# A change to a kernel

A Trainium2 kernel in raw Bass. Each change is traced through the code before it is run; then its result is given, and at the end why.

## The inputs

From the reference program:

~~~python
kernel_name = 'mk_conv_attn_hybrid_d2_conv_nhwc128_r4_942bb1'
~~~

The reference program's inputs, by name, type and shape:

~~~text
x: float32 [16, 56, 56, 32]
L0_conv_norm1_g: float32 [32]
L0_conv_norm1_b: float32 [32]
L0_conv_qkv_w: float32 [96, 32]
L0_conv_qkv_b: float32 [96]
L0_conv_out_w: float32 [32, 32]
L0_conv_out_b: float32 [32]
L0_conv_pe_table: float32 [4, 169]
L0_conv_norm2_g: float32 [32]
L0_conv_norm2_b: float32 [32]
L0_conv_mlp_w1: float32 [128, 32]
L0_conv_mlp_b1: float32 [128]
L0_conv_mlp_w2: float32 [32, 128]
L0_conv_mlp_b2: float32 [32]
L1_attn_Wq: float32 [32, 32]
L1_attn_bq: float32 [32]
L1_attn_Wk: float32 [32, 32]
L1_attn_bk: float32 [32]
L1_attn_Wv: float32 [32, 32]
L1_attn_bv: float32 [32]
L1_ffn_gate_w: float32 [16, 32]
L1_ffn_gate_b: float32 [16]
L1_ffn_weight1: float32 [16, 33, 128]
L1_ffn_weight2: float32 [16, 129, 32]
~~~

## The kernel

This version passes the check below. Parts that the changes do not touch are left out, as marked.

~~~python
from contextlib import ExitStack
import numpy as np
import concourse.bass as bass
from concourse import mybir
F32 = mybir.dt.float32
F16 = mybir.dt.float16
ALU = mybir.AluOpType
ACT = mybir.ActivationFunctionType
AX_X = mybir.AxisListType.X
B, H, W, C = 16, 56, 56, 32
S = H * W
WS, SHIFT, NH = 7, 3, 4
HD = C // NH
HIDDEN = 4 * C
L = WS * WS
GB = 4
G = B // GB
NC = H // WS
CT = WS * W
NU = W // WS // 2
HALO = H + SHIFT
WIDE = W + SHIFT
CHUNKS = G * NC
SP = W // 2
PI = S // SP
T = 128
NT = -(-S // T)
TL = S - (NT - 1) * T
KN = 448
NK = S // KN
QC = 4 * T
NQ = -(-S // QC)
E, TOP, EH = 16, 8, 128
DEPTH = 8
# ... lines 35 to 45 stand in the diff
               ("head4", NH), ("even2", 2), ("blk8", PB), ("vmix", 128), ("one", 8), ("eps", 1)):
    CONST[_n] = (_at, _w)
    _at += _w
NCONST = _at
def shape_constants():
    p = np.arange(128)
    c = np.zeros((128, NCONST), np.float32)
    def put(name, value):
        at, w = CONST[name]
# ... lines 55 to 75 left out
def conv_attention_moe(nc, a, cst_d, out):
    ctx = ExitStack()
    with ctx:
# ... lines 79 to 81 left out
        def sem(name):
            return ctx.enter_context(nc.semaphore(name))
# ... lines 84 to 87 left out
        wp = sb("wp", [128, 4 * 128])
        w1t = sb("w1t", [128, HIDDEN])
        w1f = sb("w1f", [128, GB, HIDDEN])
        w2t = sb("w2t", [128, C])
        wsmall = sb("wsmall", [128, 5, GB, C])
        w1raw = sb("w1raw", [128, GB, C])
        w2raw = sb("w2raw", [C, HIDDEN])
        wrep = sb("wrep", [128, 5, C])
        wbd = sb("wbd", [128, 3, 128])
        wsum = sb("wsum", [128, GB])
        wgate = sb("wgate", [128, GB, E])
        pv = sb("pv", [128, 16])
        bv = sb("bv", [128, 17])
# ... lines 101 to 105 left out
        wvb = sb("wvb", [C + 1, C + 1])
        wvo = sb("wvo", [128, C + 1])
        gateb = sb("gateb", [128, 1])
        relb = sb("relb", [128, NH, L])
        relr = sb("relr", [128, NH, L])
        gn = sb("gn", [128, G, 4])
        bns = sb("bns", [128, NC, 6])
        mb = sb("mb", [128, 16])
        gnc = sb("gnc", [128, G])
# ... lines 115 to 120 left out
        at = [0]
        def carve(n, parts=128):
            v = arena[0:parts, at[0]:at[0] + n]
# ... lines 124 to 130 stand in the diff
        sd = carve(3 * CT).rearrange("p (k n) -> p k n", k=3)
        rs = carve(3 * CT).rearrange("p (k n) -> p k n", k=3)
        xn = carve(2 * CT).rearrange("p (i n) -> p i n", i=2)
        xn2 = carve(CT)
        qz = carve(2 * CT).rearrange("p (i n) -> p i n", i=2)
# ... lines 136 to 142 stand in the diff
        oc = carve(CT)
        gh = carve(GB * CT).rearrange("p (j n) -> p j n", j=GB)
# ... lines 145 to 158 stand in the diff
        w2b = carve(E, C)
        late_at = at[0]
        ua = carve(QC)
        rden = carve(8)
# ... lines 163 to 170 stand in the diff
        half = sb("half", [128, NT])
        at[0] = 0
        xft = arena[:, 0:3 * 2 * QC].rearrange("p (i g n) -> p i g n", i=3, g=2)
        mt = carve(NT * 128).rearrange("p (t n) -> p t n", t=NT)
        lg = [carve(S) for _ in range(2)]
        pooled = carve(E * B, C + 1).rearrange("p (e b) -> p e b", e=E)
        eh = carve(E * B)
        eo = carve(E * B, C)
        bdo = arena[:, 0:2 * PB * C].rearrange("p (o b c) -> p o b c", o=2, b=PB)
# ... lines 180 to 186 stand in the diff
        ps = ctx.enter_context(nc.psum_tensor("ps", [128, 8, 512], F32))
        def cv(name, parts=128, at_=0):
            o, w = CONST[name]
            return cst[at_:at_ + parts, o:o + w]
        G1, B1N, QB, KB, VB, OB, G2, B2N, M2B, M1B = range(10)
# ... lines 192 to 197 stand in the diff
        s_wt = sem("weights_transposed")
        s_wb = sem("bias_products")
# ... lines 200 to 206 stand in the diff
        conv = {n: sem("conv_" + n) for n in (
            "qk", "qz", "kz", "score", "vprod", "bias", "max", "sub", "exp", "sum", "rsum", "prob", "ptrans", "pcopy_a",
            "pcopy_b", "pcopy_c", "vcopy", "av", "oc", "hid", "gelu", "y", "t1", "rt", "stored")}
        ln = [{n: sem(f"norm{k + 1}_{n}") for n in ("center", "square", "var", "std", "rstd", "norm")} for k in range(3)]
        prep = {n: sem("prep_" + n) for n in ("load0", "load1", "proj", "hi", "lo", "xt", "xcopy", "rt", "rcopy", "ones", "stored_a", "stored_b")}
        att = {n: sem("attn_" + n) for n in (
            "load0", "load1", "score1", "ring", "maxall", "mrow", "score2", "exp",
            "av", "acopy", "out", "rden", "o", "tok", "sum", "mean", "diff", "square", "ss", "var", "rstd", "xf")}
        moe = {n: sem("moe_" + n) for n in (
# ... lines 216 to 218 left out
        VB_, PT_, XB, YB, ZB = 2, 3, 5, 6, 7
        x_d = a["x"].rearrange("b h w c -> b (h w) c")
        out_d = out.rearrange("b h w c -> b (h w) c")
        def col(v):
            return v.rearrange("(n o) -> n o", o=1)
        def image(g, row, rows):
            return ximg[:, g * HALO + row:g * HALO + row + rows, :]
        def on(n):
            return 0 <= n < CHUNKS
        def tile_rows(t):
            return T if t < NT - 1 else TL
        def chunk_tiles(c):
            return range(4 * c, min(4 * c + 4, NT))
        def chunk_cols(c):
            return min(QC, S - QC * c)
# ... lines 234 to 257 left out
        NTURN = len(turns)
# ... lines 259 to 274 left out
        PLACES = {(6, 3): (1, 3, 5), (6, 4): (0, 2, 4, 6), (7, 3): (1, 3, 5), (7, 4): (1, 3, 5, 7)}
        def jobs_at(k, place, last):
            first, n = jobs_until(k), jobs_until(k + 1) - jobs_until(k)
            at_ = PLACES[scores_of[k], n] if k < NTURN - 1 else (2,) * n
            return [(first + i, *jobs[first + i]) for i in range(n) if at_[i] == place and not (last and jobs[first + i][0])]
        MB = 4
# ... lines 281 to 288 left out
        SB, AVB = 3, 3
# ... lines 290 to 306 left out
        NX = -(-NT // 4)
        HALVES = (1, 0)
        MH = S // 2
# ... lines 310 to 316 stand in the diff
            count = [0]
            def load(dst, src):
# ... lines 319 to 329 stand in the diff
            load(wsmall[0:E, 4, 0, :], a["L1_ffn_gate_w"])
            load(w1raw[:, 0, :], a["L0_conv_mlp_w1"])
            load(w2raw[:, :], a["L0_conv_mlp_w2"])
            qkvb = a["L0_conv_qkv_b"]
# ... lines 334 to 342 stand in the diff
                load(wqkraw[C * j:C * (j + 1), 0, :], a["L1_attn_Wq"])
# ... lines 344 to 361 stand in the diff
                with sp.Fori(0, NC) as c:
                    it = g * NC + c
# ... lines 364 to 368 left out
            sp.wait_ge(conv["stored"], 32 * G * NC)
            def load_group(g):
                sp.dma_start(xgr[g % 2], xa_g[g]).then_inc(prep[f"load{g % 2}"], 16)
                sp.dma_start(rgr[g % 2], res_g[g]).then_inc(prep[f"load{g % 2}"], 16)
            qk_g = qk_d.rearrange("k (g p) n -> k g p n", g=G)
            qk_b = qk_d.rearrange("k (b p) n -> k b p n", b=B)
            load_group(0)
            load_group(1)
# ... lines 377 to 386 stand in the diff
                for a_, z, done in ((0, 4, "stored_a"), (4, NK, "stored_b")):
                    sp.wait_ge(prep["hi"], 2 * (NK * g + z))
                    sp.wait_ge(prep["lo"], 2 * (NK * g + z))
                    for k in range(4):
                        sp.dma_start(qk_g[k, g, :, KN * a_:KN * z], hl[:, k, KN * a_:KN * z]).then_inc(prep[done], 16)
                sp.wait_ge(prep["xt"], NK * (g + 1))
                sp.wait_ge(prep["rt"], NK * (g + 1))
                if g < G - 2:
                    load_group(g + 2)
                if g == G - 2:
                    sp.wait_ge(prep["stored_a"], 64)
                    sp.wait_ge(prep["stored_b"], 64)
                    sp.wait_ge(prep["xcopy"], NK)
# ... lines 400 to 403 left out
            sp.wait_ge(prep["stored_a"], 64 * G)
            sp.wait_ge(prep["stored_b"], 64 * G)
            sp.wait_ge(prep["xcopy"], NK * G)
            sp.dma_start(w1e, a["L1_ffn_weight1"].rearrange("e d h -> d e h")).then_inc(moe["weights"], 16)
            sp.dma_start(w2e, a["L1_ffn_weight2"][:, 0:EH, :].rearrange("e h o -> h e o")).then_inc(moe["weights"], 16)
            sp.dma_start(w2b, a["L1_ffn_weight2"][:, EH:EH + 1, :].rearrange("e h o -> (h o) e")).then_inc(moe["weights"], 16)
# ... lines 410 to 415 left out
            def store(dst, src):
                sp.dma_start(dst, src).then_inc(moe["stored"], 16)
                stores[0] += 1
            for o in range(2):
                runs = [(PB - 1, PB, PB)] if HALVES[o] else [(B - 1, 0, 1), (0, 1, PB - 1)]
                for c in range(NQ):
                    sp.wait_ge(moe["add"], NP2 * o + min(2 * c + 2, NP2))
# ... lines 423 to 430 left out
        def _(pool):
            pool.memset(relr[:, :, :], 0.0).then_inc(s_clear, 1)
            pool.memset(wvb[:, :], 0.0).then_inc(s_clear, 1)
# ... lines 434 to 440 stand in the diff
                                   .broadcast_to([113, GB * NH, L]), ALU.subtract).then_inc(conv["sub"], 1)
            def probabilities(u):
                i = u % 2
                pool.tensor_tensor(pr[0:113, i, :].rearrange("p (m k) -> p m k", k=64)[:, :, 0:L],
                                   ex[0:113, i, :].rearrange("p (m k) -> p m k", k=L),
                                   mx[0:113, 2 + i, :].rearrange("p (m o) -> p m o", o=1)
                                   .broadcast_to([113, GB * NH, L]), ALU.mult).then_inc(conv["prob"], 1)
            def residual(n):
                pool.tensor_tensor(rt[:, :], t1[:, :], xa[:, :], ALU.add).then_inc(conv["rt"], 1)
# ... lines 450 to 474 left out
            pool.wait_ge(conv["t1"], G * NC)
            pool.memset(xf[:, 0:NT - 1, :, C - 1:C], 1.0).then_inc(prep["ones"], 1)
            pool.wait_ge(prep["ones"], 1)
            pool.memset(xf[0:TL, NT - 1, :, C - 1:C], 1.0).then_inc(prep["ones"], 1)
# ... lines 479 to 493 left out
            def center_slot(b):
# ... lines 495 to 500 left out
                pool.tensor_tensor(lnq[:, :, :], lnc[:, :, :], lnc[:, :, :], ALU.mult).then_inc(att["square"], 1)
            def normalize_slot(b, p=None):
# ... lines 503 to 505 left out
                if p is not None:
                    pool.wait_ge(att[f"load{p}"], b * 56 + 112 - 56 * p)
                pool.wait_ge(s_pow, b + 1)
                pool.tensor_tensor(xf[:, :, bass.ds(k, 1), :].rearrange("p t o c -> p (t o) c"), lnc[:, :, :],
                                   per_tile(lnv[:, 4, :]), ALU.mult).then_inc(att["xf"], 1)
# ... lines 511 to 528 left out
            pool.wait_ge(att["var"], B + 1)
            pool.tensor_tensor(lnv[:, 4, :], lnv[:, 3, :], half[:, :], ALU.pow).then_inc(att["rstd"], 1)
# ... lines 531 to 551 stand in the diff
                       .then_inc(ln[0]["square"], 1)
                elif k == 1:
                    act.activation(sq[:, :], ps[:, XB, 0:CT], ACT.Square, bias=bv[:, BO:BO + 1]).then_inc(ln[1]["square"], 1)
                else:
                    act.activation(sq[:, :], ps[:, YB, 0:CT], ACT.Square).then_inc(ln[2]["square"], 1)
            def log_of(k):
                act.activation(sd[:, k, :], ps[:, ZB, 0:CT], ACT.Ln, bias=cv("eps")[:, 0:1]).then_inc(ln[k]["std"], 1)
            def rstd(k):
                act.activation(rs[:, k, :], sd[:, k, :], ACT.Exp, scale=-0.5).then_inc(ln[k]["rstd"], 1)
            def log_and_exp():
                act.preload_act_table_set("natural_log_exp_and_others")
            def exponentials(u):
                act.activation(ex[0:113, u % 2, :], sc[0:113, u % 2, :], ACT.Exp).then_inc(conv["exp"], 1)
# ... lines 565 to 572 left out
            def weighted_copy(u):
                at_ = 4 * C * 2 + 2 * L * (u % 2)
# ... lines 575 to 577 left out
            def queries(n):
                for i in range(2):
                    last = act.activation(qz[:, i, :], ps[:, YB, 0:CT], ACT.Identity, bias=bv[:, BQM + i:BQM + i + 1],
                                          scale=bv[:, SQM + i:SQM + i + 1])
                last.then_inc(conv["qz"], 1)
# ... lines 583 to 589 stand in the diff
                    weighted_copy(1)
                if on(k):
# ... lines 592 to 605 left out
                if on(k):
                    act.wait_ge(ln[2]["center"], k + 1)
# ... lines 608 to 617 left out
                if on(k + 1):
                    act.wait_ge(ln[1]["center"], k + 2)
# ... lines 620 to 693 left out
            def image_steps(b, p, first=False, last=False):
                for k in range(NTURN):
                    for x in turns[k]:
                        if x >= DEPTH or not first:
                            act.wait_ge(att["av"], b * NSTEP + x - DEPTH + 1)
                        for w_, m, rows, n, _ in units[x]:
                            w = place_of(w_, last)
                            act.wait_ge(att["score2"], b * (NUNIT - NQ) + score_no(w_))
                            act.activation(pk[0:rows, x % DEPTH, QC * m:QC * m + n], ps[0:rows, w % SB, 0:n], ACT.Exp,
                                           scale=float(C) ** -0.5).then_inc(att["exp"], 1)
# ... lines 704 to 728 left out
            def logits_copy(o, n):
                f = o * NX + n
                act.wait_ge(moe["logit"], f + 1)
                act.activation(lg[o][:, QC * n:QC * n + chunk_cols(n)], ps[:, f % 3, 0:chunk_cols(n)], ACT.Identity,
                               bias=gateb[:, 0:1]).then_inc(moe["logitc"], 1)
# ... lines 734 to 758 left out
            def expert_gelu():
                act.wait_ge(moe["hid"], 1)
                act.activation(eh[:, :], ps[:, 4, 0:E * B], ACT.Gelu).then_inc(moe["gelu"], 1)
# ... lines 762 to 784 left out
        def _(dve):
            steps = [0]
            def step(ins, wait=True):
                steps[0] += 1
                ins.then_inc(s_vec, 1)
                if wait:
                    dve.wait_ge(s_vec, steps[0])
# ... lines 792 to 826 stand in the diff
                dve.tensor_tensor(wbd[:, i, :].rearrange("p (j c) -> p j c", j=GB), bcast(wrep[:, i, :], GB), mask("blk4", C),
                                  ALU.mult)
            dve.tensor_tensor(wp[:, 256:384].rearrange("p (j c) -> p j c", j=GB), bcast(wrep[:, 3, :], GB), mask("blk4", C),
                              ALU.mult)
            dve.tensor_tensor(wgate[:, :, :], bcast(wrep[:, 4, 0:E], GB), mask("blk4", E), ALU.mult)
# ... lines 832 to 840 left out
            dve.tensor_reduce(wsum[:, :], wo, AX_X, ALU.add)
            step(dve.memset(wvb[C:C + 1, C:C + 1], 1.0))
            dve.scalar_tensor_tensor(wo, wsum[:, :].rearrange("p (j o) -> p j o", o=1).broadcast_to([128, GB, C]),
                                     -1.0 / C, wo, ALU.mult, ALU.add)
            dve.tensor_scalar(wp[:, 384:512], wbd[:, 2, :], pv[:, G1:G1 + 1], None, ALU.mult)
# ... lines 846 to 868 stand in the diff
                                  ps[0:113, 0:2, 0:2 * NH * L].rearrange("p b (j n) -> p b j n", j=2),
                                  relb[0:113, :, :].rearrange("p (b j h) k -> p b j (h k)", b=1, j=1)
                                  .broadcast_to([113, 2, 2, NH * L]), ALU.add).then_inc(conv["bias"], 1)
# ... lines 872 to 875 left out
            def sums(u):
# ... lines 877 to 881 left out
                dve.reciprocal(mx[0:113, 2 + i, :], mx[0:113, 2 + i, :]).then_inc(conv["rsum"], 1)
# ... lines 883 to 886 left out
            def values_copy(u):
                dve.tensor_tensor(vs[0:113, u % 2, :].rearrange("p (m a c) -> p m a c", a=2, c=C),
# ... lines 889 to 891 left out
                                  .broadcast_to([113, 2 * GB, 2, C]), ALU.mult).then_inc(conv["vcopy"], 1)
            def normalize(n, k):
                if k == 0:
                    dve.scalar_tensor_tensor(xn[:, n % 2, :], ps[:, YB, 0:CT], gnc[:, n // NC:n // NC + 1], rs[:, 0, :], ALU.add,
                                             ALU.mult).then_inc(ln[0]["norm"], 1)
# ... lines 897 to 899 left out
                else:
                    dve.tensor_tensor(xa[:, :], ps[:, YB, 0:CT], rs[:, 2, :], ALU.mult).then_inc(ln[2]["norm"], 1)
# ... lines 902 to 912 left out
            for k in range(-2, CHUNKS):
# ... lines 914 to 952 left out
                if on(k + 2):
# ... lines 954 to 957 left out
                    dve.wait_ge(conv["bias"], 4 * k + 11)
# ... lines 959 to 966 left out
                if on(k + 2):
# ... lines 968 to 970 left out
                    dve.wait_ge(conv["bias"], 4 * k + 12)
# ... lines 972 to 974 left out
            def low_part(g, n, i):
                j = 4 * (NK * g + n) + 2 * i
                dve.wait_ge(prep["hi"], 2 * (NK * g + n) + i + 1)
                if g:
                    dve.wait_ge(prep["stored_a" if n < 4 else "stored_b"], 64 * g)
                dve.scalar_tensor_tensor(hl[:, 2 * i + 1, KN * n:KN * n + KN], ps[:, j % 8, 0:KN], bqk[:, i:i + 1],
                                         hl[:, 2 * i, KN * n:KN * n + KN], ALU.add, ALU.subtract).then_inc(prep["lo"], 1)
            def residual_copy(g, n):
                j = 4 * (NK * g + n) + 3
                k, rows = len(chunk_tiles(n)), tile_rows(4 * n)
                dve.wait_ge(prep["rt"], NK * g + n + 1)
                src = ps[0:rows, j % 8, 0:128 * k].rearrange("p (t b c) -> p b t c", b=GB, c=C)
# ... lines 987 to 989 left out
                else:
                    dve.tensor_copy(tok[0:rows, GB * g + 1:B, 4 * n:4 * n + k, :], src[:, 0:GB - 1])
                    dve.tensor_copy(tok[0:rows, 0:1, 4 * n:4 * n + k, :], src[:, GB - 1:GB]).then_inc(prep["rcopy"], 1)
            for g in range(G):
                for n in range(NK):
                    low_part(g, n, 0)
# ... lines 996 to 1001 stand in the diff
                mine = pair_units(u)
                t, k, at_ = mine[0] // NK, len(mine), MB + 2 * (j % 2)
                rows = tile_rows(t)
                assert tile_rows(mine[-1] // NK) == rows
# ... lines 1006 to 1009 left out
                if u == last_pair(c):
                    k, rows = len(chunk_tiles(c)), tile_rows(4 * c)
                    dve.wait_ge(att["ring"], done)
                    at_ = 4 * ((NQ * p + c) % 2)
# ... lines 1014 to 1016 left out
            def weighted(b, p, c):
# ... lines 1018 to 1023 left out
                dve.reciprocal(rden[0:rows, 0:k], o4[:, :, C]).then_inc(att["rden"], 1)
                dve.wait_ge(att["rden"], b * NQ + c + 1)
                rd = rden[0:rows, 0:k].rearrange("p (t o) -> p t o", o=1).broadcast_to([rows, k, C])
                dve.tensor_tensor(oa[0:rows, i, 0:k, :], o4[:, :, 0:C], rd, ALU.mult).then_inc(att["o"], 1)
            def sum_slot(b):
# ... lines 1029 to 1033 left out
                dve.tensor_reduce(lnv[:, 0, :], tb, AX_X, ALU.add).then_inc(att["sum"], 1)
            def mean_slot(b):
                dve.wait_ge(att["sum"], b + 1)
                dve.tensor_scalar(lnv[:, 1, :], lnv[:, 0, :], 1.0 / C, None, ALU.mult).then_inc(att["mean"], 1)
            def square_sum(b):
                dve.wait_ge(att["square"], b + 1)
                dve.tensor_reduce(lnv[:, 2, :], lnq[:, :, :], AX_X, ALU.add).then_inc(att["ss"], 1)
# ... lines 1041 to 1115 left out
            def add_tiles(o, j):
# ... lines 1117 to 1120 left out
                dve.tensor_tensor(v, v, ps[0:rows, (NP2 * o + j) % 4, 0:PB * C * n].rearrange("p (t b c) -> p b t c", b=PB, c=C), ALU.add)\
                   .then_inc(moe["add"], 1)
# ... lines 1123 to 1142 left out
                    add_tiles(o, j)
        @block.tensor
        def _(pe):
# ... lines 1146 to 1178 stand in the diff
                for i in range(2):
                    for hf in range(2):
# ... lines 1181 to 1213 left out
            def out_projection(n):
                pe.matmul(ps[:, XB, 0:CT], wp[:, 256:384], oc[:, :], start=True, stop=True).then_inc(ln[1]["center"], 1)
# ... lines 1216 to 1235 left out
            for k in range(-3, CHUNKS):
# ... lines 1237 to 1291 left out
                if on(k + 2):
                    pe.wait_ge(conv["bias"], 4 * k + 11)
# ... lines 1294 to 1319 left out
            def produce(b, p, u, j, done):
                if not (isinstance(done, int) and done <= 0):
                    pe.wait_ge(att["ring"], done)
                if u == 0:
# ... lines 1324 to 1331 stand in the diff
                pe.wait_ge(att["maxall"], b * NQ + c + 1)
                if not (isinstance(done, int) and done <= 0):
                    pe.wait_ge(att["exp"], done)
                for t in chunk_tiles(c):
                    rows, i = tile_rows(t), t % 4
                    at_ = 4 * ((NQ * p + c) % 2) + i
# ... lines 1338 to 1340 left out
            def second_scores(b, p, x, i, last_image):
# ... lines 1342 to 1344 left out
                               1 if isinstance(b, int) and b == 0 else b * NUNIT + 2 + row_unit[NQ] - NUNIT)
                w, m, _, _, mine = units[x][i]
                bank, done = turn(place_of(w, last_image), 1 if isinstance(b, int) and b == 0 else NUNIT, SB)
# ... lines 1348 to 1356 stand in the diff
                c, tiles, _ = steps2[x]
                n = chunk_cols(c)
# ... lines 1359 to 1364 left out
                for i, (t, at_) in enumerate(tiles):
                    parts = 4 if t == NT - 1 and full else 2 if alone else 1
                    w = n // parts
                    for h in range(parts):
                        g = h if parts == 4 else 2 * i + h if parts == 2 else (2 * (turn_of.index(x) % 2) + i if full else t % 4)
                        last = pe.matmul(ps[C * g:C * (g + 1), AVB, w * h:w * h + w], vf[p][:, t, :],
                                         pk[:, x % DEPTH, at_ + w * h:at_ + w * h + w],
                                         start=(t < 4), stop=(t >= NT - 4), skip_group_check=True)
                last.then_inc(att["av"], 1)
# ... lines 1374 to 1381 stand in the diff
                for k in range(NTURN):
                    mine = [(x, i) for x in turns[k] for i in range(len(units[x]))]
# ... lines 1384 to 1392 left out
                    for i, x in enumerate(turns[k - 1]):
# ... lines 1394 to 1397 left out
                        if i == 0 and k in row_turn and not (last and row_turn[k] == NQ):
                            c = row_turn[k]
                            bank, done = turn(row_unit[c], 1 if isinstance(b, int) and b == 0 else NUNIT, SB)
# ... lines 1401 to 1558 left out
~~~

## The check

Each version is built for the chip and then run in the instruction-level simulator with its race detector on. The run must end, and the outputs must be finite and agree with the reference within bounds. A version can fail by a data race, a semaphore race, a deadlock, NaN or inf, wrong values, a read of memory that it has not written, or a refusal by the build. The simulator fills memory that was never written with NaN and refuses most reads of bytes that still belong to an earlier tile. The race detector takes semaphore waits and drains, with what follows from them, as order. Queue order serves between TensorE's matmuls and transposes, except in the row-tile case below; on another engine it does not order a compute instruction's write after an earlier compute instruction's read, whatever the distance. It also counts as data races, when nothing orders them, two engines on one PSUM bank and 32-partition quadrant, reads included; two matmuls from different row tiles of one tiling mode into one bank and quadrant; and two Pool instructions in which different Q7 cores both read or both write the same 16 partitions, the cores being counted from each operand's start partition. A wait on an engine's compute instruction covers its earlier compute instructions. Most reads of SBUF or PSUM bytes last written under another tensor's name are refused, padding included.

## Change 1, to the kernel above

~~~diff
--- before.py
+++ after.py
@@ -35,11 +35,13 @@
 PB = 8
 NEG = -3.0e38
 FP = NK * NT
-VS_GN = 2 * G
-VS_REP = VS_GN + 3
-VS_FOLD = VS_REP + 4
-VS_BV = VS_FOLD + 1
-VS_STAGE0 = VS_BV + 2
+VS_AGGR = (1, 4, 10, 13)
+VS_REP = 2
+VS_FOLD = 8
+VS_BV = 11
+VS_CG = 14
+VS_STAGE0 = 16
+XN = 4
 CONST = {}
 _at = 0
 for _n, _w in (("ident", 128), ("negident", 128), ("center", 128), ("mean", 128), ("vhead", 2 * C), ("blk4", GB),
@@ -124,7 +126,7 @@
             at[0] += n
             assert at[0] <= ARENA
             return v
-        xin = carve(GB * SP * C, PI).rearrange("p (b n c) -> p b n c", b=GB, c=C)
+        xin = carve(2 * GB * SP * C, PI).rearrange("p (i b n c) -> p i b n c", i=2, b=GB, c=C)
         xin2 = carve(2 * GB * SP * C, PI).rearrange("p (i n b c) -> p i n b c", i=2, b=GB, c=C)
         at[0] = 0
         sq = carve(CT)
@@ -136,7 +138,6 @@
         kz = carve(NH * CT).rearrange("p (h n) -> p h n", h=NH)
         sc = carve(2 * GB * NH * L).rearrange("p (i n) -> p i n", i=2)
         ex = carve(2 * GB * NH * L).rearrange("p (i n) -> p i n", i=2)
-        pr = carve(2 * GB * NH * 64).rearrange("p (i n) -> p i n", i=2)
         mx = carve(4 * GB * NH).rearrange("p (i n) -> p i n", i=4)
         pt = carve(2 * 8 * 113).rearrange("p (i n) -> p i n", i=2)
         vs = carve(2 * GB * 128).rearrange("p (i n) -> p i n", i=2)
@@ -145,14 +146,18 @@
         t1 = carve(CT)
         xa = carve(CT)
         rt = carve(CT)
+        assert at[0] >= 4 * GB * SP * C
+        pr = carve(2 * GB * NH * 64).rearrange("p (i n) -> p i n", i=2)
         cg = carve(G * 128).rearrange("p (g n) -> p g n", g=G)
         at[0] = 0
-        xgr = [carve(S) for _ in range(2)]
+        PAD = NT * T - S
+        xpad = [carve(S + PAD // 2) for _ in range(2)]
+        xgr = [v[:, 0:S] for v in xpad]
         rgr = [carve(S) for _ in range(2)]
         hl = carve(4 * S // 2).bitcast(F16).rearrange("p (k n) -> p k n", k=4)
-        q2 = [xgr[i][:, 0:S // 2].bitcast(F16) for i in range(2)]
-        k2 = [xgr[i][:, S // 2:S].bitcast(F16) for i in range(2)]
-        at[0] = 2 * S
+        q2 = [xpad[i][:, 0:(S + PAD) // 2].bitcast(F16) for i in range(2)]
+        k2 = [xpad[i][:, S // 2:S + PAD // 2].bitcast(F16) for i in range(2)]
+        at[0] = 2 * S + PAD
         pk = carve(DEPTH * 2 * QC).rearrange("p (i n) -> p i n", i=DEPTH)
         w1e = carve(E * EH, C + 1).rearrange("p (e h) -> p e h", e=E)
         w2e = carve(E * C).rearrange("p (e c) -> p e c", e=E)
@@ -163,8 +168,8 @@
         oa = carve(2 * 4 * C).rearrange("p (i t c) -> p i t c", i=2, t=4)
         lnc = carve(NT * C).rearrange("p (t c) -> p t c", t=NT)
         lnv = carve(5 * NT).rearrange("p (i t) -> p i t", i=5)
-        assert at[0] <= 6 * S
-        at[0] = 6 * S
+        assert at[0] <= 6 * S + PAD
+        at[0] = 6 * S + PAD
         lnq = carve(NT * C).rearrange("p (t c) -> p t c", t=NT)
         vf = [carve(NT * C).rearrange("p (t n) -> p t n", t=NT) for _ in range(2)]
         mxp = carve(2 * (FP + 1)).rearrange("p (i n) -> p i n", i=2)
@@ -180,7 +185,7 @@
         m8 = carve(16).rearrange("p (i n) -> p i n", i=2)
         st = carve(8).rearrange("p (i n) -> p i n", i=2)
         mk = [carve(S), lg[0]]
-        assert at[0] <= 2 * S + DEPTH * 2 * QC
+        assert at[0] <= 2 * S + PAD + DEPTH * 2 * QC
         at[0] = late_at
         pe_ = carve(S)
         assert NT * 128 <= 2 * S
@@ -192,6 +197,7 @@
         BK, BV, BO, B1, BKH, BQM, SQM = 0, 1, 2, 3, 4, 8, 12
         s_cst = sem("constants_loaded")
         s_w = sem("weights_loaded")
+        s_v = sem("vectors_loaded")
         s_bias = sem("relative_bias_loaded")
         s_clear = sem("cleared")
         s_vec = sem("setup_vector_steps")
@@ -200,7 +206,10 @@
         s_xin = sem("input_loaded")
         s_xt = sem("input_transposed")
         s_xorder = sem("input_ordered")
-        s_xe = sem("input_evacuated")
+        s_xs = sem("input_statistics")
+        s_xc = sem("input_copied_scalar")
+        s_xd = sem("input_copied_vector")
+        s_xh = sem("input_halo")
         s_gsd = sem("groupnorm_std")
         s_clear2 = sem("attention_cleared")
         s_pow = sem("pow_steps")
@@ -310,7 +319,7 @@
         NP2 = -(-NT // 2)
         def half_slot(o, b):
             return PB * HALVES[o] + b
-        weights = 5 + 2 + 9 + GB - 1 + 1 + 4 * GB + 2 + PB
+        weights = 5 + 2 + GB - 1 + 1 + 4 * GB + 2 + PB
         @block.sync
         def _(sp):
             sp.dma_start(cst[:, :], cst_d).then_inc(s_cst, 16)
@@ -319,11 +328,12 @@
                 sp.dma_start(dst, src).then_inc(s_w, 16)
                 count[0] += 1
             def load_input(g):
-                if g:
-                    sp.wait_ge(s_xorder, g)
-                sp.dma_start(xin.rearrange("p b n c -> p b (n c)"), x_d[GB * g:GB * (g + 1)].rearrange("b (p n) c -> p b (n c)", p=PI))\
-                  .then_inc(s_xin, 16)
+                if g >= 2:
+                    sp.wait_ge(s_xorder, g - 1)
+                sp.dma_start(xin[:, g % 2].rearrange("p b n c -> p b (n c)"),
+                             x_d[GB * g:GB * (g + 1)].rearrange("b (p n) c -> p b (n c)", p=PI)).then_inc(s_xin, 16)
             load_input(0)
+            load_input(1)
             for i in range(3):
                 load(wsmall[0:C, i, 0, :], a["L0_conv_qkv_w"][C * i:C * (i + 1), :])
             load(wsmall[0:C, 3, 0, :], a["L0_conv_out_w"])
@@ -334,9 +344,7 @@
             for k, v in ((G1, a["L0_conv_norm1_g"]), (B1N, a["L0_conv_norm1_b"]), (QB, qkvb[0:C]), (KB, qkvb[C:2 * C]),
                          (VB, qkvb[2 * C:3 * C]), (OB, a["L0_conv_out_b"]), (G2, a["L0_conv_norm2_g"]),
                          (B2N, a["L0_conv_norm2_b"]), (M2B, a["L0_conv_mlp_b2"])):
-                load(pv[0:C, k:k + 1], col(v))
-            load_input(1)
-            vectors = count[0]
+                sp.dma_start(pv[0:C, k:k + 1], col(v)).then_inc(s_v, 16)
             load(pv[:, M1B:M1B + 1], col(a["L0_conv_mlp_b1"]))
             sp.wait_ge(s_clear, 2)
             for j in range(GB):
@@ -344,18 +352,18 @@
                 load(wqkraw[C * j:C * (j + 1), 1, :], a["L1_attn_Wk"])
                 load(bqk[C * j:C * (j + 1), 0:1], col(a["L1_attn_bq"]))
                 load(bqk[C * j:C * (j + 1), 1:2], col(a["L1_attn_bk"]))
-            load_input(2)
             load(wvb[0:C, 0:C], a["L1_attn_Wv"])
             load(wvb[C:C + 1, 0:C], a["L1_attn_bv"].rearrange("(o n) -> o n", o=1))
             for b in range(PB):
                 load(gateb[E * b:E * (b + 1), :], col(a["L1_ffn_gate_b"]))
-            sp.wait_ge(s_w, 16 * vectors)
+            sp.wait_ge(s_v, 16 * 9)
             for j in range(1, GB):
                 load(pv[C * j:C * (j + 1), 0:M1B], pv[0:C, 0:M1B])
             assert count[0] == weights
-            load_input(3)
+            load_input(2)
             sp.wait_ge(s_bias, 16 * L)
             sp.dma_start(relr[64:64 + L, :, :], relr[0:L, :, :]).then_inc(s_bias, 16)
+            load_input(3)
             xa_g = xa_d.rearrange("(g p) n -> g p n", g=G)
             res_g = res_d.rearrange("(g p) n -> g p n", g=G)
             with sp.Fori(0, G) as g:
@@ -377,10 +385,10 @@
             def load_image(b, p, first=False):
                 for k, rows in ((0, 0), (1, C), (0, 2 * C)):
                     src = qk_b[k, b] if isinstance(b, int) else qk_b[k, bass.ds(b, 1)].rearrange("o p n -> (o p) n")
-                    sp.dma_start(q2[p][rows:rows + C, :], src).then_inc(att[f"load{p}"], 16)
+                    sp.dma_start(q2[p][rows:rows + C, 0:S], src).then_inc(att[f"load{p}"], 16)
                 for k, rows in ((2, 0), (2, C), (3, 2 * C)):
                     src = qk_b[k, b] if isinstance(b, int) else qk_b[k, bass.ds(b, 1)].rearrange("o p n -> (o p) n")
-                    sp.dma_start(k2[p][rows:rows + C, :], src).then_inc(att[f"load{p}"], 16)
+                    sp.dma_start(k2[p][rows:rows + C, 0:S], src).then_inc(att[f"load{p}"], 16)
                 v = xf[:, :, b, :] if isinstance(b, int) else xf[:, :, bass.ds(b, 1), :].rearrange("p t o c -> p (t o) c")
                 sp.dma_start(vf[p], v).then_inc(att[f"load{p}"], 16)
             for g in range(G):
@@ -434,7 +442,15 @@
             pool.memset(half[:, :], -0.5).then_inc(s_clear, 1)
             pool.memset(tok[:, 0, :, :], 0.0).then_inc(s_clear, 1)
             pool.memset(tok[:, 1:B, NT - 1, :], 0.0).then_inc(s_clear, 1)
-            pool.wait_ge(s_clear, 5)
+            pool.memset(pr[:, :, :], 0.0).then_inc(s_clear, 1)
+            pool.wait_ge(s_clear, 6)
+            for g in range(G):
+                img = image(g, 0, HALO)
+                pool.wait_ge(s_xc, XN * (g + 1))
+                pool.wait_ge(s_xd, (NK - XN) * (g + 1))
+                pool.tensor_copy(img[:, 0:SHIFT, SHIFT:], img[:, H:HALO, SHIFT:])
+                pool.tensor_copy(img[:, 0:SHIFT, 0:SHIFT], img[:, H:HALO, W:WIDE])
+                pool.tensor_copy(img[:, SHIFT:, 0:SHIFT], img[:, SHIFT:, W:WIDE]).then_inc(s_xh, 1)
             def subtract(u):
                 s3 = sc[0:113, u % 2, :].rearrange("p (m k) -> p m k", k=L)
                 pool.tensor_tensor(s3, s3, mx[0:113, u % 2, :].rearrange("p (m o) -> p m o", o=1)
@@ -531,21 +547,38 @@
         @block.scalar
         def _(act):
             tab = a["L0_conv_pe_table"].rearrange("h (y x) -> h y x", x=2 * WS - 1)
-            act.wait_ge(s_clear, 2)
+            act.preload_act_table_set("natural_log_exp_and_others")
+            act.wait_ge(s_clear, 1)
             for qy in range(WS):
-                if qy < G:
-                    g = qy
-                    act.wait_ge(s_xin, 16 * (g + 1))
-                    if g >= 2:
-                        act.wait_ge(s_xt, NK * (g - 1))
-                    act.activation(xin2[:, g % 2], xin.rearrange("p b n c -> p n b c"), ACT.Copy).then_inc(s_xorder, 1)
                 for qx in range(WS):
                     p = WS * qy + qx
                     act.dma_start(relr[p:p + 1, :, :].rearrange("p h (y x) -> p h y x", x=WS),
                                   tab[:, qy:qy + WS, qx:qx + WS].rearrange("h y (o x) -> o h y x", o=1))\
                        .then_inc(s_bias, 16)
-            act.wait_ge(s_vec, VS_GN)
-            act.activation(gn[:, :, 2], gn[:, :, 1], ACT.Sqrt, bias=cv("eps")[:, 0:1]).then_inc(s_gsd, 1)
+            def order_input(g):
+                act.wait_ge(s_xin, 16 * (g + 1))
+                if g >= 2:
+                    act.wait_ge(s_xt, NK * (g - 1))
+                act.activation(xin2[:, g % 2], xin[:, g % 2].rearrange("p b n c -> p n b c"), ACT.Copy).then_inc(s_xorder, 1)
+            def copy_input(g):
+                img = image(g, 0, HALO)
+                for n in range(XN):
+                    act.wait_ge(s_xt, NK * g + n + 1)
+                    act.activation(img[:, SHIFT:, SHIFT:].rearrange("p r (h j) -> p j r h", j=SP)[:, 4 * n:4 * n + 4],
+                                   ps[:, n, 0:KN].rearrange("p (j r h) -> p j r h", j=4, h=2), ACT.Copy).then_inc(s_xc, 1)
+            def group_deviation(g):
+                act.wait_ge(s_vec, VS_AGGR[g])
+                act.activation(gn[:, g, 2:3], gn[:, g, 1:2], ACT.Ln, bias=cv("eps")[:, 0:1]).then_inc(s_gsd, 1)
+                act.wait_ge(s_gsd, 2 * g + 1)
+                act.activation(gn[:, g, 3:4], gn[:, g, 2:3], ACT.Exp, scale=-0.5).then_inc(s_gsd, 1)
+            act.wait_ge(s_cst, 16)
+            order_input(0)
+            order_input(1)
+            for g in range(G):
+                copy_input(g)
+                if g + 2 < G:
+                    order_input(g + 2)
+                group_deviation(g)
             def square(n, k):
                 if k == 0:
                     act.activation(sq[:, :], ps[:, YB, 0:CT], ACT.Square, bias=gnc[:, n // NC:n // NC + 1])\
@@ -583,7 +616,6 @@
             def gelu(j):
                 act.activation(gh[:, j, :], ps[:, (XB, YB, XB, YB)[j], 0:CT], ACT.Gelu, bias=bv[:, B1:B1 + 1])\
                    .then_inc(conv["gelu"], 1)
-            log_and_exp()
             for k in range(-3, CHUNKS):
                 if on(k + 1):
                     act.wait_ge(conv["av"], 4 * k + 6)
@@ -792,35 +824,34 @@
             def bcast(v, n):
                 return v.rearrange("p (o c) -> p o c", o=1).broadcast_to([v.shape[0], n, v.shape[1]])
             dve.wait_ge(s_cst, 16)
-            for g in range(G):
+            def input_group(g):
                 img = image(g, 0, HALO)
                 for n in range(NK):
                     dve.wait_ge(s_xt, NK * g + n + 1)
-                    dve.bn_stats(bns[:, n, :], ps[:, n, 0:KN])
-                    dve.tensor_copy(img[:, SHIFT:, SHIFT:].rearrange("p r (h j) -> p j r h", j=SP)[:, 4 * n:4 * n + 4],
-                                    ps[:, n, 0:KN].rearrange("p (j r h) -> p j r h", j=4, h=2)).then_inc(s_xe, 1)
-                dve.wait_ge(s_xe, NK * (g + 1))
-                dve.tensor_copy(img[:, 0:SHIFT, SHIFT:], img[:, H:HALO, SHIFT:])
-                dve.tensor_copy(img[:, 0:SHIFT, 0:SHIFT], img[:, H:HALO, W:WIDE])
-                step(dve.tensor_copy(img[:, SHIFT:, 0:SHIFT], img[:, SHIFT:, W:WIDE]))
+                    dve.bn_stats(bns[:, n, :], ps[:, n, 0:KN]).then_inc(s_xs, 1)
+                    if n >= XN:
+                        dve.tensor_copy(img[:, SHIFT:, SHIFT:].rearrange("p r (h j) -> p j r h", j=SP)[:, 4 * n:4 * n + 4],
+                                        ps[:, n, 0:KN].rearrange("p (j r h) -> p j r h", j=4, h=2)).then_inc(s_xd, 1)
+                dve.wait_ge(s_xs, NK * (g + 1))
                 step(dve.bn_aggr(gn[:, g, 0:2], bns[:, 0:NK, :].rearrange("p c s -> p (c s)")))
-            assert steps[0] == VS_GN
-            dve.wait_ge(s_gsd, 1)
-            step(dve.reciprocal(gn[:, :, 3], gn[:, :, 2]))
-            for g in range(G):
-                last = dve.tensor_scalar(cg[:, g, :], cv("center"), gn[:, g, 3:4], None, ALU.mult)
-            step(last)
+                assert steps[0] == VS_AGGR[g]
+            def center_weights(g):
+                dve.wait_ge(s_gsd, 2 * g + 2)
+                step(dve.tensor_scalar(cg[:, g, :], cv("center"), gn[:, g, 3:4], None, ALU.mult))
+            input_group(0)
             dve.wait_ge(s_w, 16 * weights)
             for i in range(4):
                 dve.tensor_copy(wsmall[0:C, i, 1:GB, :], bcast(wsmall[0:C, i, 0, :], GB - 1))
             dve.tensor_copy(wsmall[0:E, 4, 1:GB, :], bcast(wsmall[0:E, 4, 0, :], GB - 1))
             step(dve.tensor_copy(w1raw[:, 1:GB, :], bcast(w1raw[:, 0, :], GB - 1)))
             assert steps[0] == VS_REP
+            center_weights(0)
+            input_group(1)
             dve.wait_ge(s_wt, 1)
-            dve.tensor_copy(wrep[:, 0:4, :], ps[:, 4, 0:128].rearrange("p (i c) -> p i c", i=4))
-            dve.tensor_copy(wrep[:, 4, 0:E], ps[:, 4, 128:128 + E])
-            dve.tensor_copy(w1t[:, :], ps[:, 5, 0:128])
-            step(dve.tensor_copy(w2t[:, :], ps[:, 6, 0:C]))
+            dve.tensor_copy(wrep[:, 0:4, :], ps[:, ZB, 0:128].rearrange("p (i c) -> p i c", i=4))
+            dve.tensor_copy(wrep[:, 4, 0:E], ps[:, ZB, 128:128 + E])
+            dve.tensor_copy(w1t[:, :], ps[:, ZB, 144:272])
+            step(dve.tensor_copy(w2t[:, :], ps[:, ZB, 272:304]))
             def mask(name, n):
                 return cv(name).rearrange("p (j o) -> p j o", o=1).broadcast_to([128, GB, n])
             for i in range(3):
@@ -846,23 +877,27 @@
             step(dve.tensor_scalar(wp[:, 0:256], wbd[:, 0:2, :].rearrange("p i c -> p (i c)"), pv[:, G1:G1 + 1], None,
                                    ALU.mult))
             assert steps[0] == VS_FOLD
+            center_weights(1)
+            input_group(2)
             dve.wait_ge(s_wb, 1)
-            dve.tensor_scalar(bv[:, 16:17], ps[:, 4, 0:1], pv[:, QB:QB + 1], float(HD) ** -0.5, ALU.add, ALU.mult)
+            dve.tensor_scalar(bv[:, 16:17], ps[:, ZB, 304:305], pv[:, QB:QB + 1], float(HD) ** -0.5, ALU.add, ALU.mult)
             dve.tensor_scalar(bv[:, SQM:SQM + 2], cv("even2"), float(HD) ** -0.5, None, ALU.mult)
-            dve.tensor_scalar(bv[:, BK:BK + 1], ps[:, 4, 1:2], pv[:, KB:KB + 1], None, ALU.add)
-            dve.tensor_scalar(bv[:, B1:B1 + 1], ps[:, 5, 0:1], pv[:, M1B:M1B + 1], None, ALU.add)
-            step(dve.tensor_scalar(bv[:, BV:BV + 1], ps[:, 4, 2:3], pv[:, VB:VB + 1], None, ALU.add))
+            dve.tensor_scalar(bv[:, BK:BK + 1], ps[:, ZB, 305:306], pv[:, KB:KB + 1], None, ALU.add)
+            dve.tensor_scalar(bv[:, B1:B1 + 1], ps[:, ZB, 307:308], pv[:, M1B:M1B + 1], None, ALU.add)
+            step(dve.tensor_scalar(bv[:, BV:BV + 1], ps[:, ZB, 306:307], pv[:, VB:VB + 1], None, ALU.add))
             assert steps[0] == VS_BV
+            center_weights(2)
+            input_group(3)
+            center_weights(3)
+            assert steps[0] == VS_CG
             dve.tensor_scalar(bv[:, BQM:BQM + 2], cv("even2"), bv[:, 16:17], None, ALU.mult)
             dve.tensor_scalar(bv[:, BKH:BKH + NH], cv("head4"), bv[:, BK:BK + 1], None, ALU.mult)
             dve.wait_ge(s_wb, 2)
-            dve.tensor_copy(wvo[:, :], ps[:, 5, 8:9 + C])
-            dve.tensor_scalar(gnc[:, :], ps[:, 6, 0:G], -1.0, None, ALU.mult)
-            step(dve.tensor_copy(bv[:, BO:BO + 1], ps[:, 4, 3:4]))
+            dve.tensor_copy(wvo[:, :], ps[:, ZB, 320:321 + C])
+            dve.tensor_scalar(gnc[:, :], ps[:, ZB, 360:360 + G], -1.0, None, ALU.mult)
+            step(dve.tensor_copy(bv[:, BO:BO + 1], ps[:, ZB, 356:357]))
             dve.wait_ge(s_bias, 16 * (L + 1))
-            dve.tensor_copy(relb[:, :, :], relr[:, :, ::-1])
-            dve.memset(pr[:, :, :], 0.0)
-            step(dve.memset(ps[:, 0:VB_ + 1, :], 0.0))
+            step(dve.tensor_copy(relb[:, :, :], relr[:, :, ::-1]))
             assert steps[0] == VS_STAGE0
             def bias(u):
                 dve.tensor_tensor(sc[0:113, u % 2, :].rearrange("p (b j n) -> p b j n", b=2, j=2),
@@ -996,6 +1031,7 @@
                     low_part(g, n, 1)
                     residual_copy(g, n)
             for p in range(2):
+                dve.memset(k2[p][0:96, S:S + PAD], 0.0)
                 last = dve.memset(k2[p][96:97, :], 1.0)
             last.then_inc(s_clear2, 1)
             def consume(b, p, u, j, done):
@@ -1146,33 +1182,43 @@
             def ident(n):
                 return cv("ident", n)[:, 0:n]
             pe.wait_ge(s_cst, 16)
-            for g in range(G):
+            def transpose_input(g):
                 pe.wait_ge(s_xorder, g + 1)
                 for n in range(NK):
                     if g:
-                        pe.wait_ge(s_xe, NK * (g - 1) + n + 1)
+                        pe.wait_ge(s_xs, NK * (g - 1) + n + 1)
+                        if n < XN:
+                            pe.wait_ge(s_xc, XN * (g - 1) + n + 1)
+                        else:
+                            pe.wait_ge(s_xd, (NK - XN) * (g - 1) + n - XN + 1)
                     for j in range(4):
                         k = 4 * n + j
                         last = pe.transpose(ps[:, n, PI * j:PI * (j + 1)], xin2[:, g % 2, k].rearrange("p b c -> p (b c)"), ident(PI))
                     last.then_inc(s_xt, 1)
+            transpose_input(0)
+            transpose_input(1)
             pe.wait_ge(s_vec, VS_REP)
             for i in range(4):
-                pe.transpose(ps[:, 4, C * i:C * (i + 1)], wsmall[0:C, i, :, :].rearrange("p j c -> p (j c)"), ident(C))
-            pe.transpose(ps[:, 4, 128:128 + E], wsmall[0:E, 4, :, :].rearrange("p j c -> p (j c)"), ident(E))
-            pe.transpose(ps[:, 5, 0:128], w1raw[:, :, :].rearrange("p j c -> p (j c)"), ident(128))
-            pe.transpose(ps[:, 6, 0:C], w2raw[:, :], ident(C)).then_inc(s_wt, 1)
+                pe.transpose(ps[:, ZB, C * i:C * (i + 1)], wsmall[0:C, i, :, :].rearrange("p j c -> p (j c)"), ident(C))
+            pe.transpose(ps[:, ZB, 128:128 + E], wsmall[0:E, 4, :, :].rearrange("p j c -> p (j c)"), ident(E))
+            pe.transpose(ps[:, ZB, 144:272], w1raw[:, :, :].rearrange("p j c -> p (j c)"), ident(128))
+            pe.transpose(ps[:, ZB, 272:304], w2raw[:, :], ident(C)).then_inc(s_wt, 1)
+            transpose_input(2)
             pe.wait_ge(s_vec, VS_FOLD)
             for i in range(3):
-                pe.matmul(ps[:, 4, i:i + 1], wbd[:, i, :], pv[:, B1N:B1N + 1], start=True, stop=True)
-            pe.matmul(ps[:, 5, 0:1], w1t[0:C, :], pv[0:C, B2N:B2N + 1], start=True, stop=True).then_inc(s_wb, 1)
+                pe.matmul(ps[:, ZB, 304 + i:305 + i], wbd[:, i, :], pv[:, B1N:B1N + 1], start=True, stop=True)
+            pe.matmul(ps[:, ZB, 307:308], w1t[0:C, :], pv[0:C, B2N:B2N + 1], start=True, stop=True).then_inc(s_wb, 1)
+            transpose_input(3)
             pe.wait_ge(s_vec, VS_BV)
-            pe.matmul(ps[:, 5, 8:9 + C], cv("vmix", C + 1), wvb[:, :], start=True, stop=True)
+            pe.matmul(ps[:, ZB, 320:321 + C], cv("vmix", C + 1), wvb[:, :], start=True, stop=True)
+            pe.wait_ge(s_vec, VS_CG)
             for g in range(G):
-                pe.matmul(ps[:, 6, g:g + 1], cg[:, g, :], gn[:, g, 0:1], start=True, stop=True)
-            pe.matmul(ps[:, 4, 3:4], wp[:, 256:384], bv[:, BV:BV + 1], start=True, stop=False)
-            pe.matmul(ps[:, 4, 3:4], cv("center"), pv[:, OB:OB + 1], start=False, stop=True).then_inc(s_wb, 1)
+                pe.matmul(ps[:, ZB, 360 + g:361 + g], cg[:, g, :], gn[:, g, 0:1], start=True, stop=True)
+            pe.matmul(ps[:, ZB, 356:357], wp[:, 256:384], bv[:, BV:BV + 1], start=True, stop=False)
+            pe.matmul(ps[:, ZB, 356:357], cv("center"), pv[:, OB:OB + 1], start=False, stop=True).then_inc(s_wb, 1)
             pe.wait_ge(s_vec, VS_STAGE0)
             pe.wait_ge(s_clear, 5)
+            pe.wait_ge(s_xh, G)
             def variance(k):
                 pe.matmul(ps[:, ZB, 0:CT], cv("mean"), sq[:, :], start=True, stop=True).then_inc(ln[k]["var"], 1)
             def scores(u):
@@ -1324,8 +1370,7 @@
                     pe.wait_ge(att[f"load{p}"], b * 56 + 112 - 56 * p)
                 for n in pair_units(u):
                     t, m = n // NK, n % NK
-                    rows = tile_rows(t)
-                    last = pe.matmul(ps[0:rows, MB + 2 * (j % 2) + n % 2, 0:KN], q2[p][0:96, T * t:T * t + rows],
+                    last = pe.matmul(ps[:, MB + 2 * (j % 2) + n % 2, 0:KN], q2[p][0:96, T * t:T * t + T],
                                      k2[p][0:96, KN * m:KN * m + KN], start=True, stop=True)
                 last.then_inc(att["score1"], 1)
             def max_row(b, p, c, w, done=0):
@@ -1348,9 +1393,7 @@
                 if not (isinstance(b, int) and 1 + b * NUNIT + done <= 0):
                     pe.wait_ge(att["exp"], 1 + b * NUNIT + done)
                 for t, at_ in mine:
-                    rows = tile_rows(t)
-                    last = pe.matmul(ps[0:rows, bank, at_ % QC:at_ % QC + chunk_cols(c)],
-                                     k2[p][0:97, T * t:T * t + rows], q2[p][0:97, QC * c:QC * c + chunk_cols(c)],
+                    last = pe.matmul(ps[:, bank, at_ % QC:at_ % QC + chunk_cols(c)], k2[p][0:97, T * t:T * t + T], q2[p][0:97, QC * c:QC * c + chunk_cols(c)],
                                      start=True, stop=True)
                 last.then_inc(att["score2"], 1)
             def key_sums(b, p, x, last_image=False):
@@ -1374,8 +1417,8 @@
             def out_values(b, c):
                 pe.wait_ge(att["acopy"], b * NQ + c + 1)
                 for q in chunk_tiles(c):
-                    rows, i = tile_rows(q), q % 4
-                    last = pe.matmul(ps[0:rows, AVB, (C + 1) * i:(C + 1) * (i + 1)], ua[:, T * i:T * i + rows], wvo[:, :],
+                    i = q % 4
+                    last = pe.matmul(ps[:, AVB, (C + 1) * i:(C + 1) * (i + 1)], ua[:, T * i:T * i + T], wvo[:, :],
                                      start=True, stop=True)
                 last.then_inc(att["out"], 1)
             def image_steps(b, p, first=False, last=False):
~~~

### Trace

1. Hunks, in order:
 - VS_* renumbered; VS_AGGR, VS_CG, XN = 4 new.
 - `xin` gets two slots (stride GB*SP*C).
 - `pr` moves behind `rt`, with an assert.
 - `xpad` with PAD; `q2`, `k2` widened; later offsets shift by PAD.
 - Semaphores s_v, s_xs, s_xc, s_xd, s_xh are new; s_xe goes.
 - `weights` loses 9; two input loads are issued at once; pv loads move to s_v; loads 2 and 3 are moved.
 - Image loads write `0:S` of q2/k2.
 - Pool clears `pr` and makes the halo copies.
 - ACT orders the input, copies banks 0-3 and computes the group deviation by Ln/Exp.
 - DVE runs per-group functions; setup PSUM moves to bank ZB; the memsets of `pr` and of banks 0-2 go.
 - DVE clears the k2 padding.
 - PE interleaves transposes with setup, then uses full 128-row tiles in attention.

2. Step numbers. input_group(0) is step 1, REP 2, center_weights(0) 3, input_group(1) 4. The FOLD block kept its four steps, giving 8; then center 9, group 10, BV 11, center 12, group 13, center 14, the `BO` copy 15, relb 16. These equal VS_AGGR (1, 4, 10, 13), 2, 8, 11, 14 and 16. The numbering is consistent.

3. `xin` slots. Input plus xin2 take 4*4*28*32 = 14336 floats. Up to `rt` the arena holds 392*24 + 2*1568 + 64 + 1808 + 1024 = 15440, so `pr` and `cg` sit beyond the input and may be written early. The assert holds.

4. `load_input(0)` and `load_input(1)` now go out together, both raising s_xin, and ACT waits `s_xin, 16*(g+1)`. Could the 16 be met by increments of both? The Trainium skill's DMA page says that two DMAs in flight on one semaphore can fill the count early. That is a suspicion for C. The passing code, however, held `sp.wait_ge(s_w, 16 * vectors)` with later loads of the same queue already raising s_w, and it passed. The check therefore may not report this form, and it stays a possible fault, not a certain one.

5. `weights`: nine pv loads leave s_w, and the formula loses 9. The replication loads follow `sp.wait_ge(s_v, 16 * 9)`, so DVE's wait on s_w also covers pv rows 0:C. This closes.

6. Group evacuation, g = 0, n = 0. PE writes `ps[:, 0, 0:448]` by four transposes and raises s_xt to 1. DVE: `dve.wait_ge(s_xt, NK * g + n + 1)` waits for 1, then `bn_stats(bns[:, n, :], ps[:, n, 0:KN])` reads bank 0 on all four quadrants. ACT: `act.wait_ge(s_xt, NK * g + n + 1)` waits for the same 1, then `act.activation(img[...], ps[:, n, 0:KN]..., ACT.Copy)` reads bank 0 on all quadrants. Does anything order these two reads?
 - DVE raises s_xs after bn_stats; only PE (and DVE itself) waits on s_xs.
 - ACT raises s_xc after its copy; Pool and PE wait on s_xc, DVE does not.
 - ACT's wait on DVE, `s_vec, VS_AGGR[g]`, comes in group_deviation, after the four copies.
 - DVE's wait on ACT, `s_gsd, 2 * g + 2`, comes in center_weights, after bn_stats.
 No path exists either way.

7. The same pair for a middle trip, g = 1, n = 2: both wait s_xt >= 10 and read bank 2; DVE's center_weights(0) orders it only after ACT's group 0. For g = 3, n = 3 both wait for 25 and read bank 3. Banks 4 to 6 are read by DVE alone. The Trainium skill's PSUM page says ScalarE and VectorE reading one bank and quadrant together collide, reads against reads included, and the check counts reads. Sixteen unordered pairs stand.

8. PE refilling those banks: it waits s_xs and, for n < 4, s_xc (XN*(g-1)+n+1), else s_xd (3*(g-1)+n-3). Both readers are finished there, so the write side closes.

9. Bank ZB. Columns 0:304 for transposes, 304:308 for bias products, 320:353, 356 and 360:364 are disjoint. DVE's reads of bank 7 end before step FOLD, BV or STAGE0, whichever PE's next writes to it wait on; PE's transposes meanwhile use banks 0-6. All operands start at partition 0, so there is one row tile. No conflict.

10. Removed PSUM memset. `bias` reads columns 0:392 of banks 0-1, rows 0:113. Transposes wrote columns 0:448 of all 128 rows with finite image data, so rows 49:64 are written. In probabilities the gaps k 49:64 remain zero through Pool's new memset, so finite values against them contribute nothing, as far as the printed lines show.

11. Halo on Pool. The waits s_xc 4*(g+1) and s_xd 3*(g+1) cover all writers of image g; the three copies write disjoint bytes, none of which an earlier copy reads, and each starts at partition 0, keeping cores on their own partitions. PE waits `s_xh, G`. PE's stage 1 thus also follows ACT's copies.

12. Deadlock. ACT order_input(2) needs s_xt >= 7 and load 2, which needs s_xorder >= 1; SP's earlier waits need only s_clear 2 and s_v. load_input(3) needs s_bias, whose DMAs ACT issued first. PE's VS_REP needs input_group(0) and weights. No cycle is visible.

13. Padding. PAD = 64, xpad is 3168 floats; q2's 3200 halves end 64 halves inside k2, so the last q2 tile reads k2 columns 0:64, which are loaded. k2's own padding is cleared by DVE on rows 0:96, and row 96 by the ones memset. Finite and written.

14. Weighing: the unordered ACT and DVE reads of banks 0 to 3 are present on every schedule by the check's rule and come with the first transposed bank. The shared s_xin count is earlier but only possible as a reported fault. The forecast is a data race through a PSUM bank conflict between `bn_stats` and ACT's copy.

Verdict before the run: it fails with a data race (chance of passing: 4 in 100).

### Result

The version failed with a semaphore race.

~~~text
SemaphoreRace: Activation (I-1434) waits for semaphore $108 input_loaded >= 16, which can be met by SP (I-53) (incremented it to 16) and also by SP (I-54) (incremented it to 32): on hardware the wait may pass after either.
~~~

## Trying a fix

Step 4: I-53 and I-54 are `load_input(0)` and `load_input(1)`; ACT's wait for 16 can be met by a mix of both. A semaphore per slot closes it. Step 6's unordered bank reads are mended too: ACT must wait for `s_xs`, which follows `bn_stats`.

~~~diff
--- before.py
+++ after.py
@@ -204,5 +204,5 @@
         s_wt = sem("weights_transposed")
         s_wb = sem("bias_products")
-        s_xin = sem("input_loaded")
+        s_xin = [sem(f"input_loaded{i}") for i in range(2)]
         s_xt = sem("input_transposed")
         s_xorder = sem("input_ordered")
@@ -332,5 +332,5 @@
                     sp.wait_ge(s_xorder, g - 1)
                 sp.dma_start(xin[:, g % 2].rearrange("p b n c -> p b (n c)"),
-                             x_d[GB * g:GB * (g + 1)].rearrange("b (p n) c -> p b (n c)", p=PI)).then_inc(s_xin, 16)
+                             x_d[GB * g:GB * (g + 1)].rearrange("b (p n) c -> p b (n c)", p=PI)).then_inc(s_xin[g % 2], 16)
             load_input(0)
             load_input(1)
@@ -557,5 +557,5 @@
                        .then_inc(s_bias, 16)
             def order_input(g):
-                act.wait_ge(s_xin, 16 * (g + 1))
+                act.wait_ge(s_xin[g % 2], 16 * (g // 2 + 1))
                 if g >= 2:
                     act.wait_ge(s_xt, NK * (g - 1))
@@ -564,5 +564,5 @@
                 img = image(g, 0, HALO)
                 for n in range(XN):
-                    act.wait_ge(s_xt, NK * g + n + 1)
+                    act.wait_ge(s_xs, NK * g + n + 1)
                     act.activation(img[:, SHIFT:, SHIFT:].rearrange("p r (h j) -> p j r h", j=SP)[:, 4 * n:4 * n + 4],
                                    ps[:, n, 0:KN].rearrange("p (j r h) -> p j r h", j=4, h=2), ACT.Copy).then_inc(s_xc, 1)
~~~

Loads 2 and 3 wait for `s_xorder` 1 and 2, which follow ACT's waits for loads 0 and 1, so each slot's counts are ordered. ACT now copies a bank after its `bn_stats`; DVE does not reread banks 0 to 3 before PE refills them. `input_group(g)` needs only deviations of groups below g, so no cycle appears. One more semaphore is used. The remaining risk is a fault in the widened attention tiles or in left-out lines. Chance of passing: 77 in 100.

The patched version passed the check.

The pass confirms that one semaphore per slot cures the reported race, and the overlap of loads 0 and 1 stays; the patched version was not run on a chip. The `s_xs` wait was not tested alone, and no run reported the bank race. It gives up the overlap of `bn_stats` with ACT's copy of the same bank. "ACT must wait for `s_xs`" is too strong: an order the other way round would also separate the reads.

## Why change 1 failed

The Trainium skill's DMA page gives the deciding rule: the 16 increments come from engines that finish independently, so two DMAs in flight on one semaphore can fill the count early. A chip could therefore read `xin` slot 0 before it has landed. Before the change, `if g: sp.wait_ge(s_xorder, g)` held each later load until ACT's wait and copy for the one before had passed.

The trace in hindsight. Step 4 found the real fault and discounted it to a possible one: "The passing code, however, held `sp.wait_ge(s_w, 16 * vectors)` ... The check therefore may not report this form". That compared a wait on SP, the queue that issues those loads, with a wait on ACT, without showing the cases alike. Why the `s_w` wait passed is not settled by any printed line. The DMA rule that step 4 itself cites, and the old guard `if g:`, were enough to rank the fault as more than possible.

Step 14 repeated the error by calling the shared count "only possible" and ranking it second, though the two loads have nothing between them on any schedule.

The bank race of steps 6 and 7 is sound by the stated check but was not run to a report. The one message came from `input_loaded`, and the patched version already orders each pair of reads through `s_xs`.

To carry over. When a change moves a second DMA that raises the same semaphore closer to the first, check that its increments come after the wait for the first count, or after the increments which that wait counts. If neither holds, and no earlier wait has shown the waiter that the first has landed, a mix of both can meet the wait. One semaphore per buffer slot keeps the slots apart; loads into one slot whose counts are waited for one by one still need such an order among themselves.
